# A change to a kernel

A Trainium2 kernel in raw Bass. Each change is traced through the code before it is run; then its result is given, and at the end why.

## The inputs

From the reference program:

~~~python
kernel_name = 'mk_lm_tower_d2_tok_ids4096_r4_b8214f'
~~~

The reference program's inputs, by name, type and shape:

~~~text
x: int32 [2, 1024]
L0_tok_dim_embedding: float32 [50257, 8]
L0_tok_compatibility: float32 [8, 8]
L0_attn_Wq: float32 [1024, 1024]
L0_attn_Wk: float32 [1024, 256]
L0_attn_Wv: float32 [1024, 256]
L0_attn_Wo: float32 [1024, 1024]
L0_ffn_W_base: float32 [1024, 1024]
L0_ffn_b_base: float32 [1024]
L0_ffn_W_router: float32 [8, 1024]
L0_ffn_A: float32 [8, 16, 1024]
L0_ffn_B: float32 [8, 1024, 16]
L1_attn_Wq: float32 [1024, 1024]
L1_attn_Wk: float32 [256, 1024]
L1_attn_Wv: float32 [256, 1024]
L1_attn_Wo: float32 [1024, 1024]
L1_ffn_A: float32 [8, 16, 1024]
L1_ffn_B: float32 [8, 1024, 16]
L1_ffn_Wr: float32 [8, 1024]
L1_ffn_br: float32 [8]
~~~

## The kernel

This version passes the check below. Parts that the changes do not touch are left out, as marked.

~~~python
from contextlib import ExitStack
from itertools import count
import concourse.bass as bass
from concourse import mybir
ALU = mybir.AluOpType
ACT = mybir.ActivationFunctionType
AX_X = mybir.AxisListType.X
F32 = mybir.dt.float32
BF16 = mybir.dt.bfloat16
I32 = mybir.dt.int32
U32 = mybir.dt.uint32
ds = bass.ds
P = 128
B = 2
T = 1024
D = 1024
NT = B * T // P
TT = T // P
# ... lines 19 to 38 left out
KEEP = 128
AIM = KEEP - 3.5
MASKED = -1e18
TAKEN = -3e38
SEG = TT * (TT + 1) // 2 * P
NS = 2 * (TT - 1)
PASSES = 5
# ... lines 46 to 48 left out
WIDE = 2.0 ** 116
ALL_KEPT = -1e17
FP8 = mybir.dt.float8e4
def off(i):
    return P * i * (i + 1) // 2
def chunks(n, size=BANK):
    return [(a, min(size, n - a)) for a in range(0, n, size)]
def over_tiles(eng, step, peeled=1):
# ... lines 57 to 62 left out
def inv_sqrt(nc, dve, x, x_half, tmp, y, steps=3):
    nc.vector.tensor_scalar(y.bitcast(I32), x.bitcast(I32), -0.5, float(0x5F3759DF), ALU.mult, ALU.add)
    dve.drain()
    for _ in range(steps):
# ... lines 67 to 72 left out
def layer_norm(nc, dve, x, stats, mv, rstd, out, gather=True):
# ... lines 74 to 79 left out
    v, v_half, tmp, y = (rstd[:, k:k + 1] for k in range(4))
# ... lines 81 to 85 left out
def token_map(nc, ids, embedding, compat, const, h_dram):
    with ExitStack() as ctx:
        sb = lambda n, s, d=F32: ctx.enter_context(nc.sbuf_tensor(n, s, d))
        ps = lambda n, s: ctx.enter_context(nc.psum_tensor(n, s, F32))
        sem = lambda n: ctx.enter_context(nc.semaphore(n))
# ... lines 91 to 103 left out
        shifted, exped, prob_ready = sem("t_shifted"), sem("t_exped"), sem("t_prob_ready")
        pT_done, pT_ready, pc_done, pc_ready = sem("t_pT_done"), sem("t_pT_ready"), sem("t_pc_done"), sem("t_pc_ready")
        map_done, h_ready, stored = sem("t_map_done"), sem("t_h_ready"), [sem(f"t_stored{k}") for k in range(4)]
        with nc.Block() as block:
            @block.gpsimd
            def _(pool):
# ... lines 110 to 117 left out
            def _(sp):
# ... lines 119 to 126 left out
            def _(dve):
# ... lines 128 to 130 left out
                nc.vector.tensor_tensor(prob[:, :, :], rows[:, :, :], top[:, :].unsqueeze(2).to_broadcast([P, NT, C]),
                                        ALU.subtract).then_inc(shifted, 1)
# ... lines 133 to 137 left out
                nc.vector.tensor_tensor(prob[:, :, :], rows[:, :, :], top[:, :].unsqueeze(2).to_broadcast([P, NT, C]),
                                        ALU.mult).then_inc(prob_ready, 1)
# ... lines 140 to 148 left out
            def _(pe):
                pe.wait_ge(const_in, 32)
                pe.wait_ge(prob_ready, 1)
# ... lines 152 to 169 left out
            def _(act):
# ... lines 171 to 179 left out
def wait_alone(eng, sem, value, met, met_value):
    if isinstance(value, int):
        eng.wait_ge(sem, value)
# ... lines 183 to 187 left out
def project(nc, tag, w_in, use, w_dram, const, h_dram, qk_dram, v_dram):
    with ExitStack() as ctx:
        sb = lambda n, s, d=F32: ctx.enter_context(nc.sbuf_tensor(tag + n, s, d))
        ps = lambda n, s: ctx.enter_context(nc.psum_tensor(tag + n, s, F32))
        sem = lambda n: ctx.enter_context(nc.semaphore(tag + n))
# ... lines 193 to 204 left out
        stats, mv, rstd = sb("stats", [P, 2, 12]), sb("mv", [P, 2, 2]), sb("rstd", [P, 2, 4])
# ... lines 206 to 219 left out
        with nc.Block() as block:
            @block.sync
            def _(sp):
# ... lines 223 to 242 left out
                def step(j, par):
# ... lines 244 to 259 left out
            def _(pe):
# ... lines 261 to 291 left out
                def step(j, par, first, last):
# ... lines 293 to 305 left out
            def _(act):
# ... lines 307 to 317 left out
                def step(j, par, first, last):
# ... lines 319 to 337 left out
            def _(pool):
                def step(j, par, first, last):
# ... lines 340 to 350 left out
                    nc.gpsimd.tensor_tensor(lo, x, mid, ALU.subtract).then_inc(parts_ready, 1)
# ... lines 352 to 359 left out
            def _(dve):
# ... lines 361 to 369 left out
                def rotate(j, par, n):
# ... lines 371 to 386 left out
                    nc.vector.tensor_tensor(rot[:, par, a:e], rot[:, par, a:e], half[:, n, 0:e - a],
                                            ALU.add).then_inc(rope_done, 1)
                def step(j, par, first, last):
# ... lines 390 to 417 left out
def load_values(sp, gi, v, v_dram, arrived, wait=None):
# ... lines 419 to 422 left out
    sp.dma_start(v, v_dram[:, ds(v_at, TT * DH)]).then_inc(arrived, 16)
# ... lines 424 to 435 left out
def wait_met(eng, sem, value):
    if not (isinstance(value, int) and value <= 0):
        eng.wait_ge(sem, value)
def attention(nc, const, qk_dram, v_dram, o_dram):
# ... lines 440 to 446 left out
    WIDE = TT + 1
# ... lines 448 to 461 left out
    with ExitStack() as ctx:
        sb = lambda n, s, d=F32: ctx.enter_context(nc.sbuf_tensor("a0_" + n, s, d))
        ps = lambda n, s: ctx.enter_context(nc.psum_tensor("a0_" + n, s, F32))
        sem = lambda n: ctx.enter_context(nc.semaphore("a0_" + n))
# ... lines 466 to 470 left out
        probT = sb("probT", [P, 2, G, WIDE * P])
# ... lines 472 to 491 left out
        with nc.Block() as block:
            @block.sync
            def _(sp):
# ... lines 495 to 513 left out
            def _(pe):
                pe.wait_ge(const_ready, 1)
                def body(at, first, last):
# ... lines 517 to 565 left out
                    for s in range(STEPS):
                        turn(s)
                        if s + 2 < STEPS or not last:
# ... lines 569 to 571 left out
                    if last:
# ... lines 573 to 575 left out
            def _(pool):
                def body(at, first, last):
                    for u in range(UNITS):
                        wait_alone(pool, inv_ready, at(UNITS, u + 1), const_in, 32)
                        nc.gpsimd.tensor_copy(inv_wide[:, u % 2, :].rearrange("p (s c) -> p s c", c=DH),
                                              inv[:, u % 2, :].unsqueeze(2).to_broadcast([P, SPU, DH])).then_inc(wide_ready, 1)
                over_pairs(pool, body)
            @block.scalar
            def _(act):
                def body(at, first, last):
                    def exps(s):
# ... lines 587 to 590 left out
                        elif not first:
# ... lines 592 to 594 left out
                        nc.scalar.activation(prob[:, s % 2, 0:w], ps_s[:, s % 2, 0:w], ACT.Exp,
                                             bias=shift[:, s % 4:s % 4 + 1],
                                             accum_out=total[:, u % 2, j:j + 1]).then_inc(exp_done, 1)
# ... lines 598 to 611 left out
                    for s in range(STEPS):
                        if s + 1 < STEPS or not last:
# ... lines 614 to 617 left out
                    if last:
# ... lines 619 to 621 left out
            def _(dve):
# ... lines 623 to 625 left out
                def body(at, first, last):
# ... lines 627 to 644 left out
                    def normalise(u):
                        x = u % UNITS // UPG
                        high, low = PAIRED[u % UPG]
                        dve.wait_ge(invT_ready, at(UNITS, u + 1))
                        nc.vector.tensor_tensor(
                            o[:, x, :].rearrange("p (i c) -> p i c", c=P)[:, low:high + 1:high - low, :],
                            ps_o[:, u % 2, 0:2 * P].rearrange("p (i c) -> p i c", c=P),
                            invT[:, u % 2, :].rearrange("p (i c) -> p i c", c=P), ALU.mult).then_inc(o_ready, 1)
                    if first:
                        maxima(0)
                    for s in range(STEPS):
                        if s + 1 < STEPS or not last:
# ... lines 657 to 660 left out
                        if s % SPU == 3 and not (first and s < SPU):
                            normalise(s // SPU - 1)
                    if last:
                        invert(UNITS - 1)
                        normalise(UNITS - 1)
                over_pairs(dve, body)
def kept_attention(nc, const, qk_dram, v_dram, o_dram):
    PAIRS = B * H // 2
    PPG = G // 2
    TILES = [(m, i) for m in range(2) for i in range(TT)]
    RANKED = [(m, i) for m, i in TILES if i]
# ... lines 672 to 677 stand in the diff
        sem = lambda n: ctx.enter_context(nc.semaphore("a1_" + n))
        ident, bias_f = sb("ident", [P, P]), sb("bias_f", [P, P])
        ident_b, bias_b = sb("ident_b", [P, P], BF16), sb("bias_b", [P, P], BF16)
        table = sb("table", [P, 3, NS])
        iota, bits = sb("iota", [P, 8]), sb("bits", [P, NS])
        q, k, v = sb("q", [P, 2, G, T], BF16), sb("k", [P, 2, T], BF16), sb("v", [P, TT * DH])
        x = sb("x", [P, 2, 2 * SEG])
# ... lines 685 to 697 stand in the diff
        ends = sb("ends", [P, 2, NS])
        span, new, open_ = sb("span", [P, 2, NS]), sb("new", [P, NS]), sb("open", [P, NS], I32)
        over, equal, gap = sb("over", [P, NS]), sb("equal", [P, NS]), sb("gap", [P, NS])
        rank, nine = sb("rank", [P, NS]), sb("nine", [P, NS, 9])
        hot, pick = sb("hot", [P, NS, 8]), sb("pick", [P, NS, 8])
        limit, follow = sb("limit", [P, NS]), sb("follow", [P, NS])
        fail, marked = sb("fail", [P, NS]), sb("marked", [P, NS])
# ... lines 705 to 711 left out
        t_ready, signs_done = sem("t_ready"), sem("signs_done")
        exp_done, prob_ready = sem("exp_done"), sem("prob_ready")
# ... lines 714 to 716 left out
        def ps_seg(m, i):
            return m * SEG + off(i)
        def stages(s):
            return dict(score=s + 1 < PAIRS, search=0 <= s < PAIRS, keep=0 <= s - 1 < PAIRS, value=0 <= s - 2 < PAIRS)
        ALL = dict(score=True, search=True, keep=True, value=True)
# ... lines 722 to 730 left out
        def share(seq, part, parts):
            return seq[len(seq) * part // parts:len(seq) * (part + 1) // parts]
        with nc.Block() as block:
            @block.sync
            def _(sp):
                sp.dma_start(ident[:, :], const["ident"]).then_inc(const_in, 16)
                sp.dma_start(bias_f[:, :], const["causal"]).then_inc(const_in, 16)
                sp.dma_start(table[:, :, :], const["search"].rearrange("p (a n) -> p a n", a=3)).then_inc(const_in, 16)
# ... lines 739 to 742 left out
                def load_next(g):
                    load_queries_keys(sp, g + 1, q[:, :, :, :], k[:, :, :], qk_dram, qk_in,
                                      lambda: wait_alone(sp, s_done, g * (4 * TT) + 4 * TT, const_in, 80))
# ... lines 746 to 760 left out
            def _(pe):
                pe.wait_ge(const_ready, 1)
                def slot(s, par, st):
                    def scores(n):
# ... lines 765 to 767 left out
                        if not (isinstance(s, int) and s < 0 and n < 2):
                            pe.wait_ge(x_ready, (s + 1) * (2 * TT) + (n - 1))
# ... lines 770 to 777 left out
                    def turn(n, m, i, a, w):
                        if n >= 2:
                            pe.wait_ge(probT_ready, (s - 2) * TURNED + (n - 1))
                        for c in range(0, w, P):
                            at = ps_seg(m, i) + a + c
# ... lines 783 to 791 left out
                    def values(n):
                        m, i = TILES[n]
                        strip, c = (2 * m + i // 4) * DH, i % 4 * P
                        last = [c for c in CH if c[1:3] == (m, i)][-1][0]
                        pe.wait_ge(probT_ready, (s - 2) * TURNED + (last + 2))
# ... lines 797 to 801 left out
                    if st["value"]:
                        if par == 0:
                            pe.wait_ge(v_in, (s - 2) * 8 + 16)
                        pe.wait_ge(prob_ready, (s - 2) * NS + NS)
# ... lines 806 to 808 left out
                        for n in range(2 * TT):
# ... lines 810 to 814 left out
                        values(2 * TT - 1)
                    if st["score"]:
                        for n in range(2 * TT):
# ... lines 818 to 820 left out
            def _(act):
                def slot(s, par, st):
                    def evac(n, m, i, a, w):
                        tile = TILES.index((m, i))
                        act.wait_ge(turn_done, (s - 2) * TURNED + (n + 2))
                        nc.scalar.copy(probT[:, tile % 2, a:a + w], ps_t[:, (n + 1) % 3, 0:w]).then_inc(probT_ready, 1)
                    def inverse_evac():
# ... lines 828 to 834 stand in the diff
                    def evacs(step):
                        if st["value"]:
                            for k, c in enumerate(CH):
                                if min(after[k], EVAC_PASSES * NS - 1) == step:
                                    if k == 0:
                                        inverse_evac()
                                    evac(*c)
                    def count(p):
                        if p == 0:
                            act.drain()
# ... lines 845 to 853 stand in the diff
                                evacs(p * NS + n)
                        ins.then_inc(signs_done, 1)
                        evacs(p * NS + NS - 1)
                    def exps(n, y):
                        m, i = TILES[n]
                        at, w = ps_seg(m, i), (i + 1) * P
                        if i:
                            ins = nc.scalar.activation(prob[:, y, at:at + w], x[:, y, at:at + w], ACT.Exp,
                                                       bias=shift[:, y, n:n + 1])
                        else:
                            ins = nc.scalar.activation(prob[:, y, at:at + w], x[:, y, at:at + w], ACT.Exp,
                                                       bias=shift[:, y, n:n + 1], accum_out=total[:, y, n:n + 1])
                        ins.then_inc(exp_done, 1)
                    EXPS = {2: range(0, 6), 3: range(6, 11), 4: range(11, 2 * TT)}
                    for p in range(PASSES):
                        if st["search"]:
                            count(p)
                        else:
                            for n in range(NS):
                                evacs(p * NS + n)
                        if st["search"] and p in EXPS:
                            if p == 2 and st["value"]:
                                act.wait_ge(turn_done, (s - 2) * TURNED + TURNED)
                            for n in EXPS[p]:
                                exps(n, par)
                over_slots(act, slot)
            @block.vector
            def _(dve):
                dve.wait_ge(const_in, 80)
                nc.vector.tensor_copy(ident_b[:, :], ident[:, :])
                nc.vector.tensor_copy(bias_b[:, :], bias_f[:, :]).then_inc(const_ready, 1)
# ... lines 885 to 890 stand in the diff
                dve.drain()
                for z in range(2):
                    for c in (2, 4):
                        nc.vector.tensor_copy(state[:, z, c, :], aim)
# ... lines 895 to 914 stand in the diff
                        dve.drain()
# ... lines 916 to 922 stand in the diff
                            nc.vector.scalar_tensor_tensor(out=bracket[:, z, end, 0, :], in0=dev[:, :],
# ... lines 924 to 929 stand in the diff
                        if p == PASSES - 2:
                            nc.vector.tensor_scalar(bracket[:, par, :, 1, :], bracket[:, par, :, 1, :], FADE, None, ALU.mult)
                        dve.drain()
                        nc.vector.copy_predicated(bracket[:, par, :, :, :], side[:, :, :].unsqueeze(2).to_broadcast([P, 2, 2, NS]),
                                                  state[:, par, 0:2, :].unsqueeze(1).to_broadcast([P, 2, 2, NS]))
                        nc.vector.tensor_tensor(gap[:, :], miss, miss, ALU.mult)
                        if p == 0:
                            nc.vector.tensor_tensor(new[:, :], miss, dev[:, :], ALU.mult)
                            dve.drain()
                            nc.vector.tensor_scalar(open_[:, :], gap[:, :], CLOSE ** 2, None, ALU.is_gt)
                            nc.vector.tensor_tensor(new[:, :], new[:, :], t, ALU.add)
                        else:
                            dve.drain()
                            nc.vector.tensor_tensor(span[:, :, :], low, bracket[:, par, 1, :, :], ALU.subtract)
                            nc.vector.tensor_scalar(open_[:, :], gap[:, :], CLOSE ** 2, None, ALU.is_gt)
                            dve.drain()
                            nc.vector.reciprocal(rs[:, :], span[:, 1, :])
                            nc.vector.tensor_tensor(new[:, :], span[:, 0, :], low[:, 1, :], ALU.mult)
                            dve.drain()
                            nc.vector.tensor_tensor(new[:, :], new[:, :], rs[:, :], ALU.mult)
                            dve.drain()
                            nc.vector.tensor_tensor(new[:, :], low[:, 0, :], new[:, :], ALU.subtract)
                        dve.drain()
                        nc.vector.copy_predicated(t, open_[:, :], new[:, :]).then_inc(t_ready, 1)
                    def rank_steps(n, r):
                        m, i = RANKED[n]
# ... lines 956 to 962 stand in the diff
                    def rank_some(mine):
                        todo = [rank_steps(n, k % 2) for k, n in enumerate(mine)]
                        for c in range(len(mine) + 1 if todo else 0):
                            for d in (1, 0):
                                if 0 <= c - d < len(mine):
                                    todo[c - d][d]()
# ... lines 969 to 974 stand in the diff
                        nc.vector.tensor_scalar(rank[:, :], off_aim, 0.5, KEEP - AIM, ALU.mult, ALU.add)
                        nc.vector.scalar_tensor_tensor(out=equal[:, :], in0=over[:, :], scalar=2.0 / WIDE,
                                                       in1=off_aim, op0=ALU.mult, op1=ALU.subtract)
                        dve.drain()
                        nc.vector.tensor_tensor(hot[:, :, :], iota[:, :].unsqueeze(1).to_broadcast([P, NS, 8]),
                                                rank[:, :].unsqueeze(2).to_broadcast([P, NS, 8]), ALU.is_equal)
                        dve.drain()
                        nc.vector.tensor_tensor(pick[:, :, :], hot[:, :, :], nine[:, :, 0:8], ALU.mult)
                        dve.drain()
                        nc.vector.tensor_reduce(limit[:, :], pick[:, :, :], AX_X, ALU.add)
                        nc.vector.tensor_tensor(hot[:, :, :], hot[:, :, :], nine[:, :, 1:9], ALU.mult)
                        dve.drain()
                        nc.vector.tensor_reduce(follow[:, :], hot[:, :, :], AX_X, ALU.add)
# ... lines 988 to 990 left out
                        nc.vector.scalar_tensor_tensor(out=fail[:, :], in0=equal[:, :], scalar=0.5 - 2 * AIM,
                                                       in1=fail[:, :], op0=ALU.is_ge, op1=ALU.max)
                        dve.drain()
                        nc.vector.scalar_tensor_tensor(out=marked[:, :], in0=fail[:, :], scalar=1.0, in1=bits[:, :],
                                                       op0=ALU.mult, op1=ALU.mult, accum_out=code[:, 0:1])
                        nc.vector.copy_predicated(limit[:, :], fail[:, :].bitcast(I32), everything[:, :].to_broadcast([P, NS]))
# ... lines 997 to 1004 left out
                    def select_exactly(n):
                        m, i = RANKED[n]
                        at, w = ps_seg(m, i), (i + 1) * P
# ... lines 1008 to 1019 left out
                        nc.vector.copy_predicated(x[:, y, at:at + w], lost, floor[:, :].to_broadcast([P, w]))
                        dve.drain()
                    def keep(r):
                        m, i = RANKED[r]
                        n = TILES.index((m, i))
                        at, w = ps_seg(m, i), (i + 1) * P
                        return nc.vector.scalar_tensor_tensor(out=prob[:, y, at:at + w], in0=x[:, y, at:at + w],
                                                              scalar=limit[:, r:r + 1], in1=prob[:, y, at:at + w],
                                                              op0=ALU.is_ge, op1=ALU.mult,
                                                              accum_out=total[:, y, n:n + 1])
                    def fetch(n):
                        m, i = TILES[n]
                        at, w = ps_seg(m, i), (i + 1) * P
                        dve.wait_ge(s_done, (s + 1) * (2 * TT) + (n + 1))
                        nc.vector.tensor_scalar(x[:, y, at:at + w], ps_s[:, n % 2, 0:w], 1.0, None, ALU.mult, ALU.max,
                                                accum_out=top[:, y, n:n + 1]).then_inc(x_ready, 1)
                    def normalise():
                        dve.wait_ge(pv_done, (s - 2) * (2 * TT) + 2 * TT)
                        dve.wait_ge(probT_ready, (s - 2) * TURNED + 1)
                        if not (isinstance(s, int) and s == 2):
                            dve.wait_ge(o_out, (s - 2) * 32)
                        nc.vector.tensor_tensor(o[:, :], ps_o[:, :], invT[:, :], ALU.mult).then_inc(o_ready, 1)
                    def invert():
# ... lines 1043 to 1045 left out
                        nc.vector.tensor_copy(inv_wide[:, :].rearrange("p (j q c) -> p j q c", j=4, q=4),
                                              inv[:, :].rearrange("p (q j) -> p j q", j=4).unsqueeze(3).to_broadcast(
                                                  [P, 4, 4, DH])).then_inc(inv_ready, 1)
                    def exact_where_needed():
                        dve.reg_load(which, failing[:, :])
                        with dve.If_ne(which, 0):
# ... lines 1052 to 1055 left out
                            for n in range(NS):
                                dve.reg_alu(this, which, 1 << n, ALU.bitwise_and)
                                with dve.If_ne(this, 0):
                                    select_exactly(n)
                                    if n in KEEPS[2]:
                                        keep(n)
                                dve.nop()
                        dve.nop()
                        dve.drain()
# ... lines 1065 to 1071 stand in the diff
                            rank_some(RANKS[p])
# ... lines 1073 to 1091 stand in the diff
                        if st["search"] and p < PASSES - 1:
                            narrow(p)
                            dve.drain()
                which, this = dve.alloc_register("which"), dve.alloc_register("this")
                over_slots(dve, slot)
def mixture(nc, tag, w_in, use, wo_dram, ar_dram, b_dram, base_dram, bias_dram, const, h_dram, o_dram, out_dram, turned):
    top2 = base_dram is not None
    AR = ER + NE
    with ExitStack() as ctx:
        sb = lambda n, s, d=F32: ctx.enter_context(nc.sbuf_tensor(tag + n, s, d))
        ps = lambda n, s: ctx.enter_context(nc.psum_tensor(tag + n, s, F32))
        sem = lambda n: ctx.enter_context(nc.semaphore(tag + n))
# ... lines 1104 to 1115 left out
        stats, mv, rstd = sb("stats", [P, 12]), sb("mv", [P, 2]), sb("rstd", [P, 4])
# ... lines 1117 to 1119 left out
        expd, best, at, at_f = sb("expd", [P, NE]), sb("best", [P, 8]), sb("at", [P, 8], U32), sb("at_f", [P, 2])
# ... lines 1121 to 1131 left out
        with nc.Block() as block:
            @block.sync
            def _(sp):
# ... lines 1135 to 1156 left out
                def step(j, par):
# ... lines 1158 to 1165 left out
                with sp.Fori(0, NT // 2 - 1) as r:
                    for c in (0, 1):
                        step(r * 2 + c, c)
# ... lines 1169 to 1173 left out
            def _(pe):
# ... lines 1175 to 1229 left out
                def step(j, par, first, last):
                    if not first:
                        low_transpose(j - 1)
                    if not last and not turned:
# ... lines 1234 to 1236 left out
                    if not last:
# ... lines 1238 to 1243 left out
                    if not last:
# ... lines 1245 to 1251 left out
                over_tiles(pe, step, 3)
# ... lines 1253 to 1255 left out
            def _(act):
                def evac(j, done, to, ready):
                    act.wait_ge(done, j + 1)
                    for a, n in chunks(D):
                        m = nc.scalar.copy(to[:, a:a + n], ps_t[:, a:a + n])
# ... lines 1261 to 1272 left out
                def step(j, par, first, last):
                    if not first:
                        low_evac(j - 1)
                    if not last and not turned:
                        out_evac(j + 1)
                    act.wait_ge(neg_ready, j + 1)
                    nc.scalar.activation(expd[:, :], logit[:, :], ACT.Exp, bias=neg[:, :],
                                         accum_out=total[:, :]).then_inc(exp_done, 1)
                    if not last:
# ... lines 1282 to 1285 left out
                over_tiles(act, step, 3)
                low_evac(NT - 1)
            @block.vector
            def _(dve):
                def residual(j, par):
                    dve.wait_ge(h_in[par], (j - par) * 8 + 16)
                    for n, (a, w) in enumerate(chunks(D)):
# ... lines 1293 to 1302 left out
                def route(j, par):
# ... lines 1304 to 1311 left out
                    nc.vector.tensor_scalar(neg[:, :], top[:, :], -1.0, None, ALU.mult).then_inc(neg_ready, 1)
# ... lines 1313 to 1339 left out
                    nc.vector.tensor_tensor(low[:, :].rearrange("p (e r) -> p e r", r=R),
                                            ps_a[:, 0:ER].rearrange("p (e r) -> p e r", r=R),
                                            mix[:, :].unsqueeze(2).to_broadcast([P, NE, R]),
                                            ALU.mult).then_inc(low_ready, 1)
                def finish(j, par):
# ... lines 1345 to 1350 left out
                    nc.vector.tensor_tensor(y[:, par, :], ps_y[:, :], h[:, par, :], ALU.add).then_inc(y_ready, 1)
                def step(j, par, first, last):
# ... lines 1353 to 1361 left out
def last_mixture(nc, tag, w_in, use, wo_dram, ar_dram, b_dram, bias_dram, const, h_dram, o_dram, out_dram, turned):
    AR = ER + NE
    RING = 4
    with ExitStack() as ctx:
        sb = lambda n, s, d=F32: ctx.enter_context(nc.sbuf_tensor(tag + n, s, d))
        ps = lambda n, s: ctx.enter_context(nc.psum_tensor(tag + n, s, F32))
        sem = lambda n: ctx.enter_context(nc.semaphore(tag + n))
# ... lines 1369 to 1374 left out
        stats, mv, rstd = sb("stats", [P, 12]), sb("mv", [P, 2]), sb("rstd", [P, 4])
# ... lines 1376 to 1387 left out
        with nc.Block() as block:
            @block.sync
            def _(sp):
# ... lines 1391 to 1418 left out
            def _(pe):
                def out_transposes(j):
# ... lines 1421 to 1423 left out
                    elif j:
# ... lines 1425 to 1429 left out
                def out_project(j):
# ... lines 1431 to 1435 left out
                    for c, (a, n) in enumerate(chunks(D)):
# ... lines 1437 to 1493 left out
            def _(act):
                def evac(j, done, to, ready):
                    act.wait_ge(done, j + 1)
                    for a, n in chunks(D):
                        m = nc.scalar.copy(to[:, a:a + n], ps_t[:, a:a + n])
# ... lines 1499 to 1512 left out
                def weigh(j):
                    act.wait_ge(neg_ready, j + 1)
                    nc.scalar.activation(expd[:, :], logit[:, :], ACT.Exp, bias=neg[:, :],
                                         accum_out=total[:, :]).then_inc(exp_done, 1)
# ... lines 1517 to 1528 left out
            def _(dve):
                def residual(j):
                    dve.wait_ge(h_in[j % RING], landed(j))
                    x = h[:, j % RING, :]
                    for n, (a, w) in enumerate(chunks(D)):
                        dve.wait_ge(wo_done, j * 2 + (n + 1))
                        nc.vector.tensor_tensor(x[:, a:a + w], ps_wo[:, a:a + w], x[:, a:a + w],
                                                ALU.add).then_inc(added, 1)
                        dve.drain()
                        nc.vector.bn_stats(stats[:, 6 * n:6 * n + 6], x[:, a:a + w])
                    if j:
                        dve.wait_ge(hT_done, j)
                    layer_norm(nc, dve, x, stats[:, :], mv[:, :], rstd[:, :], hn[:, :], False).then_inc(hn_ready, 1)
                def route(j):
                    dve.wait_ge(a_done, j + 1)
                    nc.vector.tensor_tensor(logit[:, :], ps_a[:, ER:AR], bias[:, 0:NE], ALU.add)
# ... lines 1545 to 1549 left out
                    nc.vector.tensor_scalar(mix[:, :], expd[:, :], inv[:, :], LORA * NE, ALU.mult, ALU.mult)
# ... lines 1551 to 1553 left out
                    nc.vector.tensor_tensor(low[:, :].rearrange("p (e r) -> p e r", r=R),
                                            ps_a[:, 0:ER].rearrange("p (e r) -> p e r", r=R),
                                            mix[:, :].unsqueeze(2).to_broadcast([P, NE, R]),
                                            ALU.mult).then_inc(low_ready, 1)
                def finish(j):
# ... lines 1559 to 1561 left out
                    nc.vector.tensor_tensor(y[:, j % 2, :], ps_y[:, :], h[:, j % RING, :], ALU.add).then_inc(y_ready, 1)
# ... lines 1563 to 1571 left out
def constants():
    import numpy as np
    from math import erf, sqrt
    inv_freq = (np.float32(1.0) / np.float32(10000.0) ** (np.arange(HALF, dtype=np.float32) / np.float32(HALF)))
    ang = np.arange(T, dtype=np.float32)[:, None] * inv_freq[None, :].astype(np.float32)
    cos, sin = np.cos(ang), np.sin(ang)
    rope = np.concatenate([cos, cos, -sin, sin], axis=1).astype(np.float32)
    rope = rope.reshape(TT, P, 2 * DH).transpose(1, 0, 2).reshape(P, TT * 2 * DH)
    rope = np.concatenate([rope * np.float32(SCALE), rope], axis=1)
    causal = np.where(np.arange(P)[None, :] > np.arange(P)[:, None], MASKED, 0.0).astype(np.float32)
    row = np.arange(P)[:, None]
    tile = np.tile(np.arange(1, TT), 2)[None, :]
    keys = tile * P + row + 1
    share = np.clip(1 - AIM / keys, 0.02, 0.98)
    low, high = np.full(share.shape, -4.0), np.full(share.shape, 4.0)
    for _ in range(40):
        z = (low + high) / 2
        under = np.vectorize(lambda a: (1 + erf(a / sqrt(2))) / 2)(z) < share
# ... lines 1590 to 1596 stand in the diff
    return {"ident": np.eye(P, dtype=np.float32), "rope": np.ascontiguousarray(rope), "causal": causal,
            "search": np.ascontiguousarray(search), "bits": np.ascontiguousarray(bits), "iota": np.ascontiguousarray(iota)}
def build(nc, t, out, const):
    dram = lambda n, s, d=F32: nc.dram_tensor(n, s, d, kind="Internal").ap()
    h0, h1 = dram("h0", (B * T, D)), dram("h1", (B * T, D))
    qk0, v0, o0 = dram("qk0", (SPLITS * QK, B * T), BF16), dram("v0", (P, HKV * NT * DH)), dram("o0", (D, B * T))
    qk1, v1, o1 = dram("qk1", (SPLITS * QK, B * T), BF16), dram("v1", (P, HKV * NT * DH)), dram("o1", (D, B * T))
# ... lines 1604 to 1612 left out
def kernel(**inputs):
    import numpy as np
    import concourse.bacc as bacc
    from concourse.bass_utils import run_bass_kernel_spmd as run
    x = {k: np.asarray(v) for k, v in inputs.items()}
    arrays = {
# ... lines 1619 to 1621 left out
        "wqkv0": np.concatenate([x["L0_attn_Wq"], x["L0_attn_Wk"], x["L0_attn_Wv"]], axis=1),
        "wo0": x["L0_attn_Wo"],
        "ar0": np.concatenate([x["L0_ffn_A"].reshape(ER, D), x["L0_ffn_W_router"]], axis=0).T,
# ... lines 1625 to 1627 left out
        "wqkv1": np.concatenate([x["L1_attn_Wq"], x["L1_attn_Wk"], x["L1_attn_Wv"]], axis=0).T,
        "wo1": x["L1_attn_Wo"].T,
        "ar1": np.concatenate([x["L1_ffn_A"].reshape(ER, D), x["L1_ffn_Wr"]], axis=0).T,
# ... lines 1631 to 1636 left out
    for group, aps in ((arrays, taps), (consts, tabs)):
        for name, a in group.items():
            a = np.ascontiguousarray(a)
# ... lines 1640 to 1645 left out
~~~

## The check

Each version is built for the chip and then run in the instruction-level simulator with its race detector on. The run must end, and the outputs must be finite and agree with the reference within bounds. A version can fail by a data race, a semaphore race, a deadlock, NaN or inf, wrong values, a read of memory that it has not written, or a refusal by the build. The simulator fills memory that was never written with NaN and refuses most reads of bytes that still belong to an earlier tile.

## Change 1, to the kernel above

~~~diff
--- before.py
+++ after.py
@@ -672,6 +672,8 @@
     CH = [(n, m, i, a, w) for n, (m, i, a, w) in enumerate(
         (m, i, a, w) for m, i in TILES for a, w in chunks((i + 1) * P))]
     NC = len(CH)
+    SHORT = [n for n, (m, i) in enumerate(RANKED) if i == 1]
+    SHORT_W = 2 * P
     with ExitStack() as ctx:
         sb = lambda n, s, d=F32: ctx.enter_context(nc.sbuf_tensor("a1_" + n, s, d))
         ps = lambda n, s: ctx.enter_context(nc.psum_tensor("a1_" + n, s, F32))
@@ -685,13 +687,13 @@
         prob = sb("prob", [P, 2, 2 * SEG])
         probT = sb("probT", [P, 2, T])
         o = sb("o", [P, BANK])
-        sign, last = sb("sign", [P, SEG], FP8), sb("last", [P, 2 * SEG], FP8)
+        sign, last = sb("sign", [P, SEG + P], FP8), sb("last", [P, 2 * SEG], FP8)
         below = sb("below", [P, 2, T])
         top, shift = sb("top", [P, 2, 2 * TT]), sb("shift", [P, 2, 2 * TT])
         total, inv = sb("total", [P, 2, 2 * TT]), sb("inv", [P, 2 * TT])
         inv_wide, invT = sb("inv_wide", [P, BANK]), sb("invT", [P, BANK])
-        stats, mv = sb("stats", [P, NS, 6]), sb("mv", [P, NS, 2])
-        var, var_h, tmp, rs, dev = (sb(n, [P, NS]) for n in ("var", "var_h", "tmp", "rs", "dev"))
+        stats, two = sb("stats", [P, NS, 6]), sb("two", [P, 1])
+        var, var_h, tmp, rs, dev, mean2 = (sb(n, [P, NS]) for n in ("var", "var_h", "tmp", "rs", "dev", "mean2"))
         state = sb("state", [P, 2, 5, NS])
         bracket = sb("bracket", [P, 2, 2, 2, NS])
         side = sb("side", [P, 2, NS], I32)
@@ -828,7 +830,7 @@
                         act.wait_ge(turn_done, (s - 2) * TURNED + 1)
                         nc.scalar.copy(invT[:, :], ps_t[:, 0, :]).then_inc(probT_ready, 1)
                     EVAC_PASSES, BETWEEN = 2, 40
-                    counted = [sum(2 + i for _, i in (RANKED * EVAC_PASSES)[:k]) + BETWEEN * (k // NS)
+                    counted = [sum(2 + i for _, i in (RANKED * EVAC_PASSES)[:k] if i > 1) + BETWEEN * (k // NS)
                                for k in range(EVAC_PASSES * NS + 1)]
                     moved = [sum(c[4] for c in CH[:k]) for k in range(NC)]
                     after = [sum(f * moved[-1] < g * counted[-1] for f in counted[1:]) for g in moved]
@@ -845,9 +847,11 @@
                         wait_alone(act, t_ready, s * PASSES + (p + 1), const_in, 80)
                         for n, (m, i) in enumerate(RANKED):
                             at, w = ps_seg(m, i), (i + 1) * P
-                            if n == TT - 1:
-                                act.drain()
-                            to = last[:, at:at + w] if p == PASSES - 1 else sign[:, off(i):off(i) + w]
+                            if n in SHORT:
+                                if n:
+                                    act.drain()
+                                continue
+                            to = last[:, at:at + w] if p == PASSES - 1 else sign[:, off(i) + P:off(i) + P + w]
                             ins = nc.scalar.activation(to, x[:, par, at:at + w], ACT.Sign, scale=-1.0, saturate=False,
                                                        bias=state[:, par, 0, n:n + 1], accum_out=state[:, par, 3, n:n + 1])
                             if n < NS - 1:
@@ -885,6 +889,7 @@
                 nc.vector.memset(code[:, :], 0.0)
                 nc.vector.memset(floor[:, :], MASKED)
                 nc.vector.memset(everything[:, :], ALL_KEPT)
+                nc.vector.memset(two[:, :], 2.0)
                 quantile, per_sign, aim = (table[:, k_, :] for k_ in range(3))
                 nc.vector.memset(ends[:, 0, :], -2 * BEND * REACH)
                 nc.vector.memset(ends[:, 1, :], 2 * BEND * REACH)
@@ -895,20 +900,34 @@
                 def slot(s, par, st):
                     y = 1 - par
                     t, miss = state[:, par, 0, :], state[:, par, 1, :]
+                    def count_short(p):
+                        dve.drain()
+                        for n in SHORT:
+                            m, i = RANKED[n]
+                            at = ps_seg(m, i)
+                            xs, tn = x[:, par, at:at + SHORT_W], state[:, par, 0, n:n + 1]
+                            if p < PASSES - 1:
+                                nc.vector.scalar_tensor_tensor(out=sign[:, m * SHORT_W:(m + 1) * SHORT_W], in0=xs, scalar=tn,
+                                                               in1=two[:, :].to_broadcast([P, SHORT_W]), op0=ALU.is_lt,
+                                                               op1=ALU.mult, saturate=False,
+                                                               accum_out=state[:, par, 3, n:n + 1])
+                            else:
+                                nc.vector.tensor_scalar(last[:, at:at + SHORT_W], xs, tn, 0.5, ALU.is_lt, ALU.subtract,
+                                                        saturate=False)
+                    def gather(n, z):
+                        m, i = RANKED[n]
+                        at = ps_seg(m, i)
+                        step = 1 if i == 1 else 2 if i < 4 else 4
+                        nc.vector.bn_stats(stats[:, n, :], x[:, z, at:at + i * P:step])
                     def start(z):
                         t0 = state[:, z, 0, :]
                         dve.drain()
-                        for n, (m, i) in enumerate(RANKED):
-                            at = ps_seg(m, i)
-                            step = 1 if i == 1 else 2 if i < 4 else 4
-                            nc.vector.bn_stats(stats[:, n, :], x[:, z, at:at + i * P:step])
+                        nc.vector.scalar_tensor_tensor(out=var[:, :], in0=stats[:, :, 2], scalar=1e-20, in1=stats[:, :, 5],
+                                                       op0=ALU.add, op1=ALU.add)
+                        nc.vector.tensor_tensor(mean2[:, :], stats[:, :, 1], stats[:, :, 4], ALU.add)
                         nc.vector.tensor_scalar(shift[:, z, :], top[:, z, :], -1.0, None, ALU.mult)
                         dve.drain()
-                        for n in range(NS):
-                            nc.vector.bn_aggr(mv[:, n, :], stats[:, n, :])
-                        dve.drain()
-                        nc.vector.tensor_scalar(var[:, :], mv[:, :, 1], 1e-20, None, ALU.add)
-                        nc.vector.tensor_scalar(var_h[:, :], mv[:, :, 1], 1e-20, -0.5, ALU.add, ALU.mult)
+                        nc.vector.tensor_scalar(var_h[:, :], var[:, :], -0.5, None, ALU.mult)
                         dve.drain()
                         inv_sqrt(nc, dve, var[:, :], var_h[:, :], tmp[:, :], rs[:, :], 1)
                         nc.vector.tensor_tensor(dev[:, :], var[:, :], rs[:, :], ALU.mult)
@@ -916,7 +935,8 @@
                         nc.vector.tensor_tensor(tmp[:, :], dev[:, :], quantile, ALU.mult)
                         nc.vector.tensor_copy(bracket[:, z, :, 1, :], ends[:, :, :])
                         dve.drain()
-                        nc.vector.tensor_tensor(t0, tmp[:, :], mv[:, :, 0], ALU.add).then_inc(t_ready, 1)
+                        nc.vector.scalar_tensor_tensor(out=t0, in0=mean2[:, :], scalar=0.5, in1=tmp[:, :], op0=ALU.mult,
+                                                       op1=ALU.add).then_inc(t_ready, 1)
                         nc.vector.tensor_tensor(dev[:, :], dev[:, :], per_sign, ALU.mult)
                         dve.drain()
                         for end, way in ((0, 1), (1, -1)):
@@ -924,6 +944,7 @@
                                                            scalar=way * 2 * REACH, in1=t0, op0=ALU.mult, op1=ALU.add)
                     def narrow(p):
                         low = bracket[:, par, 0, :, :]
+                        dve.drain()
                         dve.wait_ge(signs_done, s * PASSES + (p + 1))
                         nc.vector.tensor_tensor(miss, state[:, par, 3, :], aim, ALU.subtract)
                         nc.vector.tensor_tensor(side[:, :, :], state[:, par, 3:5, :], state[:, par, 2:4, :], ALU.is_lt)
@@ -956,7 +977,7 @@
                         at, w = ps_seg(m, i), (i + 1) * P
                         return (
                             lambda: nc.vector.scalar_tensor_tensor(out=below[:, r, 0:w], in0=last[:, at:at + w],
-                                                                   scalar=WIDE, in1=x[:, y, at:at + w], op0=ALU.mult,
+                                                                   scalar=2 * WIDE if n in SHORT else WIDE, in1=x[:, y, at:at + w], op0=ALU.mult,
                                                                    op1=ALU.min, accum_out=over[:, n:n + 1]),
                             lambda: nc.vector.max(nine[:, n, 1:9], below[:, r, 0:w]),
                         )
@@ -969,6 +990,10 @@
                             dve.drain()
                     def choose():
                         off_aim = state[:, y, 1, :]
+                        nc.vector.tensor_scalar(state[:, y, 3, SHORT[0]:SHORT[1] + 1:SHORT[1] - SHORT[0]],
+                                                over[:, SHORT[0]:SHORT[1] + 1:SHORT[1] - SHORT[0]], 2 / WIDE, 2.0 * SHORT_W,
+                                                ALU.mult, ALU.add)
+                        dve.drain()
                         nc.vector.tensor_tensor(off_aim, state[:, y, 3, :], aim, ALU.subtract)
                         nc.vector.tensor_copy(nine[:, :, 0], state[:, y, 0, :])
                         dve.drain()
@@ -1065,7 +1090,10 @@
                     RANKS = [range(0, TT - 1), range(TT - 1, NS), (), (), ()]
                     KEEPS = [(), (), range(0, TT - 1), range(TT - 1, NS - 2), range(NS - 2, NS)]
                     FETCHES = [(), (), range(0, 4), range(4, 12), range(12, 2 * TT)]
+                    GATHERS = [(), (), (), range(0, 3), range(3, NS - 4)]
                     def part(p):
+                        if st["search"]:
+                            count_short(p)
                         if st["keep"]:
                             if p == 0:
                                 wait_alone(dve, signs_done, s * PASSES, const_in, 80)
@@ -1073,19 +1101,34 @@
                             if p == 2:
                                 choose()
                                 dve.wait_ge(exp_done, (s - 1) * (2 * TT) + 2 * TT)
-                            for r in KEEPS[p]:
+                        keeps, fetches = KEEPS[p] if st["keep"] else (), FETCHES[p] if st["score"] else ()
+                        gathers = GATHERS[p] if st["score"] else ()
+                        if p == 2:
+                            for r in keeps:
                                 keep(r).then_inc(prob_ready, 1)
-                            if p == 2:
+                            if keeps:
                                 exact_where_needed()
                             dve.drain()
-                        if st["score"]:
-                            for n in FETCHES[p]:
+                            for n in fetches:
                                 fetch(n)
-                        if p == 2 and st["value"]:
-                            normalise()
+                            if st["value"]:
+                                normalise()
+                        elif p > 2:
+                            for k in range(max(len(keeps), len(fetches))):
+                                if k == len(keeps):
+                                    dve.drain()
+                                for r in keeps[k:k + 1]:
+                                    keep(r).then_inc(prob_ready, 1)
+                                for n in fetches[k:k + 1]:
+                                    fetch(n)
+                                for n in share(gathers, k, 4) if k < 4 else ():
+                                    gather(n, y)
                         if p == 4 and st["keep"]:
                             invert()
                         if p == 4 and st["score"]:
+                            dve.drain()
+                            for n in range(NS - 4, NS):
+                                gather(n, y)
                             start(y)
                     for p in range(PASSES):
                         part(p)
@@ -1590,7 +1633,9 @@
         low, high = np.where(under, z, low), np.where(under, high, z)
     slope = keys * np.exp(-z * z / 2) / np.sqrt(2 * np.pi)
     columns = (tile + 1) * P + 0.0 * row
-    search = np.stack([z, -0.5 / slope, columns - 2 * AIM], axis=1)
+    samples = np.tile([i * P / (1 if i == 1 else 2 if i < 4 else 4) for i in range(1, TT)], 2)[None, :]
+    aim = np.where(tile == 1, 2 * columns, columns) - 2 * AIM
+    search = np.stack([z / np.sqrt(samples), -0.5 / slope / np.sqrt(samples), aim], axis=1)
     search = search.reshape(P, 3 * NS).astype(np.float32)
     iota = np.broadcast_to(np.arange(16, dtype=np.float32), (P, 16))
     bits = np.broadcast_to(2.0 ** np.arange(NS, dtype=np.float32), (P, NS))
~~~

### Trace

1. Hunks in order.
 - Adds `SHORT` and `SHORT_W = 256`.
 - `sign` grows to `SEG + P`; `mv` goes; `two` and `mean2` come.
 - `counted` now omits ranks with `i == 1`.
 - ScalarE `count`: ranks in `SHORT` reach `continue` (with a drain for n = 7), and the `sign` slice moves up by P.
 - `two` is set to 2.0 by memset.
 - DVE `count_short` and `gather` are added; `start` uses raw bn_stats halves; t0 comes from `mean2`.
 - `narrow` gains a drain before its `signs_done` wait.
 - `rank_steps` uses `2 * WIDE` for short ranks; `choose` rebuilds the short counts in `state[:, y, 3, ...]`.
 - `part` interleaves keeps, fetches and gathers.
 - The host table is divided by sqrt(samples), and the short aim is doubled.

2. Names and slices. RANKED is m in {0,1} with i in 1..7, so NS = 14 and SHORT = [0, 7]. SEG = 36·128 = 4608, and `sign` has 4736 columns. DVE uses 0:256 and 256:512. ScalarE's lowest slice is off(2)+P = 384+128 = 512; its highest is off(7)+P = 3584+128 = 3712, ending at 4736. They are disjoint and in bounds. Net growth is about 76 bytes per partition.

3. Are `two` and `mean2` written before they are read? `nc.vector.memset(two[:, :], 2.0)` stands before the printed `dve.drain()` of the preamble. `mean2` is written in `start`, with several drains before t0 reads it. Both close.

4. Do the two engines collide in `state[:, par, 3, :]`? DVE writes columns 0 and 7, ScalarE the other twelve. `narrow` waits `signs_done >= s*PASSES + (p+1)` and drains first, which covers both writers. `last` is split the same way by tile. Closed.

5. Interleaving in `part`. At p = 3, keeps are ranks 7..11 (tiles 9..13) and fetches are tiles 4..11. Tile 9 is fetched at k = 5, where `k == len(keeps)` gives a drain, and its keep was at k = 0. At p = 4, keeps are tiles 14 and 15; fetch 14 comes at k = 2, after the drain at k = 2. Gathers at p = 3 read tiles 1..3, fetched at p = 2; at s = -1 the drain at k = 0 covers them. Gathers at p = 4 for ranks 3..9 read tiles up to 11, fetched at p = 3. Ranks 10..13 follow an explicit drain. Closed.

6. Numbers. bn_stats halves: sum of two M2 fields is samples × variance (up to the gap of half means), and `z / np.sqrt(samples)` undoes the factor. The mean is half of `mean2`. For a short rank, `is_lt` times 2 gives twice the count below t, against aim 2·256 − 2·AIM. A sign sum over w columns is 2·below − w in one sense; other ranks use aim w − 2·AIM, so the doubled count exceeds the sign sum by w and the aim does too. For the last pass, values are ±0.5, times 2·WIDE gives ±WIDE. Consistent.

7. ScalarE side work. The old loop called `evacs(p * NS + n)` for every n < NS - 1. Now `continue` for n = 0 and n = 7 leaves the iteration before it. Question: does any chunk fall on steps 0, 7, 14 or 21? `after[k]` counts the f in `counted[1:]` with `f * moved[-1] < g * counted[-1]`.
 - Step 7: counted[8] equals counted[7], since rank 7 adds nothing, so no g lies between them.
 - Step 14: counted[14] and counted[15] both hold the one BETWEEN, and entry 14 adds nothing. Empty.
 - Step 21: counted[22] = counted[21]. Empty.
 - Step 0: counted[1] = 0. A chunk has `after == 0` when no f satisfies f·M < g·C. `moved[0]` is the sum of an empty slice, 0, so g = 0 gives 0 < 0 false, and every other f also fails. Thus after[0] = 0.
 Chunk k = 0 belongs to step 0. Chunk 1 has g = 128, and 0 < 128·C holds, so it sits at step 1 or later.

8. What step 0 carries: `if k == 0: inverse_evac()` and then `evac(*c)` for CH[0]. The only other call path is `for n in range(NS): evacs(p * NS + n)`, taken when `st["search"]` is false. At s = 2, `value` is 0 <= s-2 and `search` is s < PAIRS, both true in the steady slots, as `ALL` has it too. So in slot 2 `count(0)` runs, n = 0 continues, and neither the copy to `invT` nor the copy of chunk 0 to `probT` is ever issued. Two `probT_ready` increments are lost.

9. Follow slot 2 with counts. PE may raise `turn_done` to 1 (inverse), 2 (chunk 0), 3 (chunk 1). ScalarE's first evacuation is n = 1: `act.wait_ge(turn_done, n + 2)` = 3, then `probT_ready` becomes 1, where the old count would be 3. Next, evac(2) needs turn_done 4, which needs turn 2; turn 2 waits `probT_ready >= 1` and could pass.
 `values(0)` waits `probT_ready >= last + 2` = 2. Only evac(2) can supply the second increment, and it needs turn 2. The body of the PE loop is left out, but the trailing `values(2*TT - 1)` after it points to values lagging by one tile, which places values(0) before turn 2. In that order PE stops at values(0) and ScalarE at evac(2).

10. Does the result depend on the hidden order? Even if turns ran further ahead, the last tile's wait is for last + 2 = (NC-1)+2 = NC+1 increments in the slot. ScalarE makes only NC-1 before the slot ends. The next slot's first evacuation waits on turns that PE issues after this wait. PE therefore never gets past `values(2*TT - 1)`, `pv_done` stops, and DVE's `normalise` waits for ever. If values(0) did get through, it would read `probT[:, 0, 0:128]` unwritten, a second possible symptom, but with the lag of one it stays behind its unmet wait.

11. Anything earlier, in slots -1, 0 and 1? There `value` is false, so the evacuations are not due. The new DVE instructions read SBUF only and write fp8 or fp32 SBUF. The step slice `SHORT[0]:SHORT[1]+1:7` picks columns 0 and 7. No earlier fault was found in steps 2 to 6. The Trainium skill does not say how the builder treats fp8 output with `saturate=False` on these DVE forms; ScalarE's Sign already writes `sign` that way, which does not settle the DVE form.

12. Weighing. The lost evacuations are certain on every schedule: they follow from `continue` and after[0] = 0. The first consequence is an unmet `probT_ready` wait on PE in the first slot that has a value stage, with ScalarE and DVE stopping behind it. An unwritten read of `probT` ranks second, a builder refusal of the new DVE operand forms third. The forecast is a hang.

Verdict before the run: it deadlocks (chance of passing: 3 in 100).

### Result

The version deadlocked.

~~~text
DeadlockException: Deadlock detected!
simulate(): machine quiescent with 53 timeline(s) still parked — deadlock:
  core 0 I-10506: parked on SemWait { wait: SyncWait { sync_type: semaphore, id: 211, ant_name: Some("a1_probT_ready"), wait_mode: sem_ge_imm, wait_value: Some(2), wait_reg: None }, receive_overhead_ns: 29 }
  core 0 I-12802: parked on SemWait { wait: SyncWait { sync_type: semaphore, id: 210, ant_name: Some("a1_turn_done"), wait_mode: sem_ge_imm, wait_value: Some(4), wait_reg: None }, receive_overhead_ns: 8 }
~~~

## Trying a fix

Steps 7 to 9 found it: `continue` skips `evacs(0)`, so `a1_probT_ready` stays below 2 while `evac(2)` awaits `a1_turn_done` 4; the shown excerpt names both. The short branch must issue its step's evacuations; restoring them there keeps every step index.

~~~diff
--- before.py
+++ after.py
@@ -851,4 +851,5 @@
                                 if n:
                                     act.drain()
+                                evacs(p * NS + n)
                                 continue
                             to = last[:, at:at + w] if p == PASSES - 1 else sign[:, off(i) + P:off(i) + P + w]
~~~

Step 0 again copies `invT` and chunk 0, so each value slot regains two `probT_ready` increments and `values(0)` meets its count of 2. Steps 7, 14 and 21 carry no chunk, and nothing is issued twice. No memory is added. The remaining risk was hidden by the hang: in slots without a score stage no printed drain parts the last `keep` from `invert`, whose first lines are left out. A numerical miss is also possible, but passing is likelier. Chance of passing: 82 in 100.

The patched version passed the check.

The pass confirms that issuing step 0's evacuations clears the hang; the patched version was not run on a chip. The patch cures the fault and gives up no part of the change. The forecast's "each value slot regains two" is too wide: slots PAIRS and PAIRS + 1 have `search` false, run the `else` loop and lost none. No fault showed between `keep` and `invert`, whose first lines are left out.

## Why change 1 failed

The rule comes from the code: an increment that a wait counts must be issued on whichever path the issuing engine takes. Before the change every rank n < NS - 1 passed `evacs(p * NS + n)`, and the last rank had its own call after the loop, so no step could be skipped.

On a chip the same waits could never be met, so it would hang too (not run).

The trace in hindsight. Steps 7 and 8 decided it, and step 9 predicted both parked values.

Step 10 is false where it says values(0) "would read `probT[:, 0, 0:128]` unwritten". The increment that could release it comes from evac(2), which writes tile 2's 384 columns into `probT[:, 0, 0:384]`, so the bytes would hold the wrong tile. On that path the buffer left unwritten is `invT`. Step 12 ranks the same "unwritten read of `probT`" second. Step 1 is false where it says that the short aim is doubled: the diff doubles only `columns` in it, as step 6 has it, and divides only the first two of the table's three parts by `np.sqrt(samples)`.

Step 9 guessed from left-out lines that values(0) precedes turn 2; the message bears this out. The pass of the patched version settles step 11's doubt about the fp8 DVE forms for the build and simulator only.

To carry over. When a loop that also issues side work gains a `continue`, list which side work is scheduled on each skipped step, including the zero-offset item that a reweighted schedule still pins to step 0, and recount the semaphore it feeds.
